# A change to a kernel

A Trainium2 kernel in raw Bass. Each change is traced through the code before it is run; then its result is given, and at the end why.

## The inputs

From the reference program:

~~~python
kernel_name = 'mk_gnn_preln_d2_gnn_r8_7d0ddf'
~~~

The reference program's inputs, by name, type and shape:

~~~text
x: float32 [1250, 1024]
src: int32 [41250]
dst: int32 [41250]
edge_type_2: int32 [41250]
L0_gnn_ln_weight: float32 [1024]
L0_gnn_W_rel: float32 [2, 1024, 286]
L0_gnn_W_root: float32 [1024, 286]
L0_gnn_conv_bias: float32 [286]
L0_gnn_wo_weight: float32 [286, 1024]
L1_gnn_W: float32 [1024, 1024]
L1_gnn_a: float32 [1, 2048]
~~~

## The kernel

This version passes the check below. Parts that the changes do not touch are left out, as marked.

~~~python
import math
import concourse.bass as bass
from concourse import mybir
from contextlib import ExitStack
def rgcn_gat_kernel(nc, x, src, dst, edge_type, ln_weight, w_rel, w_root, conv_bias, wo_weight, w_gat, a_gat, out):
    F32, R32, BF16, F16 = mybir.dt.float32, mybir.dt.float32r, mybir.dt.bfloat16, mybir.dt.float16
    I32, U16 = mybir.dt.int32, mybir.dt.uint16
    ALU, ACT, AX = mybir.AluOpType, mybir.ActivationFunctionType, mybir.AxisListType.X
    N, D = x.shape
    E = src.shape[0]
    RELS, _, F = w_rel.shape
    P = 128
    T = 125
    TILES = N // T
    KT = D // P
    CHUNKS = E // T
    CG = 3
    CP = CHUNKS // CG
    WD = 5
    PAIR = 2 * T
    WINDOWS = N // WD
    BLOCKS = RELS * TILES
    WC = BLOCKS * WD
    SLOTS = 2
    SRCS = 128
# ... lines 26 to 29 left out
    GW = 5
    NG = T // (GW * WD)
    GC = GW * WC
# ... lines 33 to 36 left out
    FT = 127
    FR = F - 2 * FT
# ... lines 39 to 41 left out
    FB = F + FH + 1
# ... lines 43 to 45 left out
    CB = T + 1
    ROUND = 12582912.0
    EPS_LN, EPS_T5, EPS_GAT, SLOPE = 1e-5, 1e-6, 1e-5, 0.1
# ... lines 49 to 51 left out
    def data(t):
        return t + 1 + CREDIT
    def room(t):
        return t + 1
    def room1(t):
        return t + 2
    def nth(t, g):
        return NG * t + g
    def done(n):
        return n + 1 + NG
    def place_in_ring(n):
        return n % (RING + MORE) if n >= RING + FIRST else n
    def buffer_free(n):
# ... lines 65 to 70 stand in the diff
        return 2 * t + h + 1
    def pieces(t):
        return ((0, HALF), (HALF, D)) if t < TILES - 1 else ((0, HALF), (HALF, HALF + HALF // 2), (HALF + HALF // 2, D))
# ... lines 74 to 86 left out
    ctx = ExitStack()
    with ctx:
        def sem(name):
            return ctx.enter_context(nc.semaphore(name))
        def sb(scope, name, shape, dt):
            return scope.enter_context(nc.sbuf_tensor(name, shape, dt))
# ... lines 93 to 99 stand in the diff
        mv = [sb(ctx, f"mv{b}", [T, 2], F32) for b in range(2)]
        ssq = [sb(ctx, f"ssq{b}", [T, 1], F32) for b in range(2)]
        dot = [sb(ctx, f"dot{b}", [T, 2], F32) for b in range(2)]
        logits = sb(ctx, "logits", [T, 2, TILES], F32)
        prep = ExitStack()
        edges_i = sb(prep, "edges_i", [CP, 3, CG, T], I32)
# ... lines 106 to 112 left out
        nothing = sb(prep, "nothing", [1, LISTED - E], F32)
# ... lines 114 to 122 left out
        adj0 = sb(zero_adj_of, "adj0", [T, BLOCKS, T], R32)
# ... lines 124 to 126 left out
        def lay(at, *rows):
            tensors = []
            for name, shape, dt in rows:
                place[name] = at
                with ExitStack() as here:
                    if at:
                        sb(here, f"below_{name}", [P, at // 2], BF16)
                    tensors.append(sb(here, name, shape, dt))
                at += -(-math.prod(shape[1:]) * (2 if dt in (BF16, F16, U16) else 4) // 32) * 32
            return tensors, at
# ... lines 137 to 139 left out
        pairs_of = lambda name, shape, dt: [(f"{name}{b}", shape, dt) for b in range(2)]
        small, at = lay(0, ("iota", [P, 2 * SRCS], F16), ("wkey", [P, 2, SLOTS * WINDOWS], F16), ("xkey", [T, 2, CHUNKS], F32), ("xlist", [T, CHUNKS], F32),
                        ("xiota", [T, GC], F16), ("xoff", [T, TILES * NG], F32), ("xhot", [T, XHOT], BF16), ("table", [1, 1], I32), ("ones_p", [P, 2], F32), ("found", [P, 1], F32), ("bias_b", [T, F], F32), ("root", [T, TILES, F], F32))
        iota, wkey, xkey, xlist, xiota, xoff, xhot, table, ones_p, found, bias_b, root = small
        (sum_16,), end1 = lay(place["xkey"], ("sum_16", [T, TILES, T], F16))
        (yT_hi2, yT_lo2), end3 = lay(place["xlist"], ("yT_hi2", [FT, len(FK), T], R32), ("yT_lo2", [FT, 2, T], R32))
        assert end3 <= place["xhot"]
        (ident_16,), end2 = lay(place["xhot"], ("ident_16", [P, P], F16))
        assert end1 <= place["xlist"] and end2 <= place["table"]
        xt, at = lay(at, *pairs_of("xt", [T, D], F32))
# ... lines 150 to 153 left out
        (wo_hi, wo_lo, wo_mix, wo_rest, yb, zb, eb, deg, yT_hi, yT_lo, adj_hi), end2 = lay(
            at, ("wo_hi", [FT, 2, D], R32), ("wo_lo", [FT, 2, D], R32), ("wo_mix", [3 * FR, D], R32), ("wo_rest", [3 * FR, D], F32), ("yb", [T, F + 2 * FR], F32), ("zb", [T, F], F32), ("eb", [T, F], F32),
            ("deg", [T, 2, RELS], F32), ("yT_hi", [FT, len(FK), T], R32), ("yT_lo", [FT, 2, T], R32), ("adj_hi", [T, BLOCKS, PAIR], R32))
        (h_hi, h_lo), h_end = lay(0, ("h_hi", [T, TILES, D], R32), ("h_lo", [T, TILES, D], R32))
        assert end1 <= h_end and end2 <= h_end
        (msg_hi, msg_lo), at = lay(h_end, ("msg_hi", [T, TILES, RELS, FP], R32), ("msg_lo", [T, TILES, RELS, F], R32))
        assert at - 8 * D >= place["msg_lo"] + 4 * 6 * RELS * F
        ahead, _ = lay(at - 8 * D, ("xt2", [T, D], F32), ("xt3", [T, D], F32))
# ... lines 162 to 165 left out
        (ring,), at = lay(at, ("ring", [P, RING, GW, HOT], BF16))
        assert end1 <= at
        (w_lo, ht0, ht1), _ = lay(at, ("w_lo", [P, KT, 2, FB], R32), *pairs_of("ht", [T, D], F32))
        ht = [ht0, ht1]
        (adj_lo,), lo_end = lay(at, ("adj_lo", [T, BLOCKS, PAIR], R32))
        (ring_more, adj_16), end2 = lay(at, ("ring_more", [P, MORE, GW, HOT], BF16), ("adj_16", [T, BLOCKS, PAIR], F16))
        late = [(f"wg{k}", [P, 2, D], R32) for k in range(4, KT)]
        (a_b, gT_hi1, gT_lo1, wg4, wg5, wg6, wg7, al_b, wg0, wg1, wg2, wg3), at = lay(
            h_end, ("a_b", [T, 2, D], F32), ("gT_hi1", [P, KT, T], R32), ("gT_lo1", [P, KT, T], R32), *late, ("al_b", [T, N], F32),
            *[(f"wg{k}", [P, 2, D], R32) for k in range(4)])
        wg = [wg0, wg1, wg2, wg3, wg4, wg5, wg6, wg7]
# ... lines 177 to 185 stand in the diff
        att, att_hi, att_lo, xr, hp = atts[0:2], atts[2:4], atts[4:6], [xr0, xr1], [hp0, hp1]
        al_at = h_end + 8192 + 2 * 4000 + 4 * 8192
        assert end1 <= al_at
        (em0, em1, rinv0, rinv1, asum0, asum1, some), end1 = lay(
            al_at + 5024, *pairs_of("em", [T, D], F32), *pairs_of("rinv", [T, 1], F32), *pairs_of("asum", [T, T], F32),
            ("some", [T, TILES // 2, T], F32))
        w_raw, wo_raw = over("w_lo", 0, "w_raw", [P, KT, 2, FB]), over("wo_lo", 0, "wo_raw", [FT, 2, D])
        wg_raw = [over(f"wg{k}", 4 * D, f"wg_raw{k}", [P, D]) for k in range(KT)]
        em, rinv, asum = [em0, em1], [rinv0, rinv1], [asum0, asum1]
        assert end1 <= at
        EARLY = TILES - 2
        ps = ctx.enter_context(nc.psum_tensor("ps", [P, 8, 512], F32))
        bank = lambda n, p, c: ps[0:p, n, 0:c]
# ... lines 199 to 202 left out
        def hots(n):
            at = place_in_ring(n)
            return (ring_first[:, n - RING] if RING <= n < RING + FIRST else ring[:, at] if at < RING else ring_more[:, at - RING])
        def counts_bank(n):
            return ps[0:T, n % 2, 0:GC].rearrange("p (n r d) -> p r n d", n=GW, d=WD)
        def columns(adj, b, g):
            first = T * b + GW * WD * g
            return adj[:, :, first:first + GW * WD].rearrange("p r (n d) -> p r n d", d=WD)
# ... lines 211 to 221 stand in the diff
        S["wraw_in"] = [sem(f"wraw_in{k}") for k in range(KT)]
        S["wo_in"] = [sem(f"wo_in{n}") for n in range(len(FK))]
        S["wg_in"] = [sem(f"wg_in{k}") for k in range(KT)]
        block = ctx.enter_context(nc.Block())
# ... lines 226 to 239 left out
        def _(sp):
            def move(to, source, signal, rows=T):
                for first, end in ((0, BAND), (BAND, rows)):
                    sp.dma_start(to[first:end], source[first:end]).then_inc(S[signal[0]][signal[1]], 16)
# ... lines 244 to 342 left out
            def store(t, b):
                for h, ends in enumerate(pieces(t)):
                    cut = slice(*ends)
                    sp.wait_ge(S["res_rdy"], half(t, h))
                    move(row(out, t)[:, cut], xr[b][:, cut], ("out_done", b))
            for b in range(2):
                sp.sem_inc(S["out_done"][b], 64)
# ... lines 350 to 358 left out
        def _(pool):
            G = nc.gpsimd
            pool.sem_inc(S["xh_rdy"], CREDIT)
            pool.sem_inc(S["asum_rdy"], CREDIT)
# ... lines 363 to 368 stand in the diff
            rounding = dict(allow_small_or_imprecise_dtypes=True)
            G.memset(ones[:], 1.0)
            G.iota(iota[:], [[1, SRCS], [0, SLOTS]], base=0, channel_multiplier=0, **rounding)
            def residual(t, b, d):
                pool.wait_ge(S["h1_rdy"], data(t))
                G.tensor_tensor(xt_of(t)[:], ht[b][:], xt_of(t)[:], ALU.add).then_inc(S["xh_rdy"], 1)
            def more_constants():
# ... lines 376 to 383 left out
                G.iota(woff[:], [[0, SLOTS], [-WC, WINDOWS]], base=0, **whole)
                G.iota(xiota[:], [[1, GC]], base=0, **whole)
                G.iota(xoff[:], [[-GC, TILES * NG]], base=0, **whole).then_inc(S["more_consts"], 1)
            def gather_windows():
                pool.wait_ge(S["span_rdy"], 1)
# ... lines 389 to 394 stand in the diff
            more_constants()
            pipeline((residual, 0), steps=(AHEAD, TILES - 2))
            gather_windows()
            pipeline((residual, 0), steps=(TILES - 2, TILES))
            def att_sum(t, b, d):
                whole = att0 if t == 0 else att[b]
                pool.wait_ge(S["att_p"], data(t))
                pool.wait_ge(S["r_ps"], room(t))
                pool.wait_ge(S["asum_rdy"], room1(t))
                G.tensor_tensor(some[:], whole[:, 0:5], whole[:, 5:10], ALU.add).then_inc(S["sum_step"], 1)
                pool.wait_ge(S["sum_step"], 3 * t + 1)
                G.tensor_tensor(some[:, 0:2], some[:, 0:2], some[:, 2:4], ALU.add).then_inc(S["sum_step"], 1)
                pool.wait_ge(S["sum_step"], 3 * t + 2)
                G.tensor_tensor(some[:, 0], some[:, 0], some[:, 1], ALU.add).then_inc(S["sum_step"], 1)
                pool.wait_ge(S["sum_step"], 3 * t + 3)
                G.tensor_tensor(asum[b][:], some[:, 0], some[:, 4], ALU.add).then_inc(S["asum_rdy"], 1)
            pipeline((att_sum, 0))
        @block.scalar
        def _(act):
            A = nc.scalar
# ... lines 415 to 417 left out
            act.sem_inc(S["el_rdy"], 2 * CREDIT)
            act.sem_inc(S["win_out"], NG)
# ... lines 420 to 424 left out
            def deviation(t, b):
                act.wait_ge(S["var_rdy"], data(t))
                A.activation(stats1[:, bass.ds(t, 1), 2], mv[b][:, 1:2], ACT.Sqrt,
                             bias=eps[0:T, 0:1]).then_inc(S["sd_rdy"], 1)
# ... lines 429 to 434 left out
            def mean_square(t, b):
# ... lines 436 to 439 left out
                A.activation(stats1[:, bass.ds(t, 1), 5], ssq[b][:], ACT.Sqrt,
                             bias=eps[0:T, 1:2], scale=1.0 / D).then_inc(S["rm_rdy"], 1)
# ... lines 442 to 502 left out
            def counts_evicted(t, b, g, usual=False):
# ... lines 504 to 508 left out
                if g == 0:
                    act.wait_ge(S["s_ps"], room(t))
                    if usual:
                        act.wait_ge(S["sum_16"], room(t))
                    else:
                        act.wait_ge(S["c_ps"], 3 * room(t))
                bank_of = counts_bank(NG * b + g)
                A.copy(columns(adj_hi, b, g), bank_of).then_inc(S["win_out"], 1)
                if usual:
                    act.wait_ge(S["win_out"], done(n))
                    whole = lambda adj: adj[:, :, T * b + GW * WD * g:T * b + GW * WD * (g + 1)]
                    A.copy(whole(adj_16), whole(adj_hi).bitcast(F32)).then_inc(S["win_16"], 1)
            def split_wo_of(n):
                    act.wait_ge(S["wo_in"][n], 32)
                    A.copy(wo_hi[:, n, :], wo_raw[:, n, :]).then_inc(S["wo_hi_rdy"], 1)
            def split_wo():
# ... lines 525 to 527 left out
                A.copy(wo_mix[:], wo_rest[:]).then_inc(S["wo_hi_rdy"], 1)
            def counts_out(t, b, d, parts=range(3)):
                for c in parts:
                    act.wait_ge(S["c_ps"], 3 * t + c + 1 + 3 * CREDIT)
                    n = min(4, TILES - 4 * c)
# ... lines 533 to 540 stand in the diff
                    act.wait_ge(S["o_ps"], room1(t))
                    to = yT_hi
                for n, (k, size) in enumerate(FK):
                    last = A.activation(to[0:size, n, :], ps[0:size, 5, n * T:(n + 1) * T], ACT.Copy, bias=-1.0)
                last.then_inc(S["yT_hi_rdy"], 1)
            act.sem_inc(S["c_used"], 2 * CREDIT)
            def load_wg(k):
                if k == 1:
                    act.wait_ge(S["sum_16"], data(TILES - 1))
                if k == 4:
                    act.wait_ge(S["s_ps"], data(TILES - 1))
                act.dma_start(wg_raw[k][:], w_gat[k * P:(k + 1) * P, :]).then_inc(S["wg_in"][k], 16)
            def split_gat_weights(ks):
                for k in ORDER[ks.start:ks.stop]:
                    act.wait_ge(S["wg_in"][k], 16)
                    A.copy(wg[k][:, 0], wg_raw[k][:]).then_inc(S["wg_hi_rdy"], 1)
# ... lines 557 to 559 left out
            def deviation2(t, b):
                act.wait_ge(S["mv2_rdy"], data(t))
                A.activation(stats2[:, bass.ds(t, 1), 0], mv[b][:, 1:2], ACT.Sqrt, bias=eps[0:T, 0:1]).then_inc(S["sd2_rdy"], 1)
            def norm2(t, b):
                act.wait_ge(S["rstd2_rdy"], data(t))
                A.activation(x1t[b][:], x1t[b][:], ACT.Relu, bias=stats2[:, bass.ds(t, 1), 1],
                             scale=stats2[:, bass.ds(t, 1), 0]).then_inc(S["g1_rdy"], 1)
            def transposed2(t, b, d):
                act.wait_ge(S["gT_ps"], data(t))
                act.wait_ge(S["h_ps"], room(t))
                for h in range(2):
# ... lines 571 to 577 stand in the diff
                    broadcast_out(t - 1, 1 - b, 2 + (1 - b))
            def broadcast_out(t, b, n):
                act.wait_ge(S["al_ps"], data(t))
                A.copy(al_b[:, bass.ds(t * T, T)], bank(n, T, T)).then_inc(S["al_rdy"], 1)
            def weighed(t, b, d):
                act.wait_ge(S["att_v"], data(t))
                A.activation(att[b][:], att[b][:], ACT.Exp, scale=-1.0).then_inc(S["att_e"], 1)
            def split_att(t, b, d):
                act.wait_ge(S["att_p"], data(t))
                act.wait_ge(S["p_ps"], half_room(t, 1))
                A.copy(att_hi[b][:], att[b][:]).then_inc(S["att_hi_rdy"], 1)
# ... lines 589 to 595 stand in the diff
            def second_layer():
                pipeline((normed2, 0), (lambda t, b, d: transposed2(t, b, d) if t >= 2 else None, 1), (projected, 2), steps=(2, TILES))
                transposed2(TILES - 1, 1, TILES // 2 - 1)
                back_to_exp()
                act.wait_ge(S["first_v"], 1)
                A.activation(att0[:, 0:EARLY], att0[:, 0:EARLY], ACT.Exp, scale=-1.0).then_inc(S["first_e"], 1)
                projected(TILES - 2, 0, TILES // 2 - 1)
                act.wait_ge(S["first_p"], 1)
                A.copy(att0_hi[:, 0:EARLY], att0[:, 0:EARLY]).then_inc(S["first_hi"], 1)
                projected(TILES - 1, 1, TILES // 2 - 1)
                act.wait_ge(S["att_v"], data(0))
                A.activation(att0[:, EARLY:TILES], att0[:, EARLY:TILES], ACT.Exp, scale=-1.0).then_inc(S["att_e"], 1)
                act.wait_ge(S["att_p"], data(0))
                A.copy(att0_hi[:, EARLY:TILES], att0[:, EARLY:TILES]).then_inc(S["att_hi_rdy"], 1)
                weighed(1, 1, 0)
                split_att(1, 1, 0)
                broadcast_out(TILES - 1, 1, 3)
                weighed(2, 0, 1)
                normalised(0, 0, 0)
# ... lines 615 to 621 stand in the diff
                def evicted(t, *groups):
                    for g in groups:
                        counts_evicted(t, t % 2, g, True)
# ... lines 625 to 701 left out
        def _(dve):
            V = nc.vector
            dve.sem_inc(S["hot_used"], NG)
# ... lines 705 to 712 stand in the diff
            links = [0]
            def link(instruction):
                links[0] += 1
# ... lines 716 to 776 left out
                V.tensor_scalar(table[:], bank(6, 1, 1), -1.0, float(E), ALU.mult, ALU.add).then_inc(S["table_rdy"], 1)
# ... lines 778 to 787 left out
                dve.sem_inc(S["ticks"], 1)
# ... lines 789 to 832 left out
            def rows_of(n):
                to = hots(n)
# ... lines 835 to 838 left out
                elif n >= 2 * (RING + MORE):
                    dve.wait_ge(S["hot_used"], buffer_free(n))
# ... lines 841 to 857 left out
            split_weights(range(2, KT))
            mean_square(0)
            variance(2, 0)
# ... lines 861 to 867 stand in the diff
            moments(4, 0, 2)
            messages(1, 1, 0)
            stage1(AHEAD, 5)
# ... lines 871 to 885 left out
            dve.wait_ge(S["table_rdy"], 1)
# ... lines 887 to 890 left out
            def all_counted(t, b, g):
# ... lines 892 to 897 left out
                if g == 0:
                    dve.wait_ge(S["c_ps"], 3 * room(t))
                V.tensor_tensor(columns(adj_lo, b, g), counts_bank(NG * b + g), columns(adj_hi, b, g).bitcast(F32), ALU.subtract).then_inc(S["win_lo"], 1)
            dve.sem_inc(S["sum_16"], CREDIT)
            def summed(t, b, d):
                mine = slice(T * b, T * (b + 1))
                dve.wait_ge(S["win_16"], done(nth(t, NG - 1)))
                dve.wait_ge(S["c_ps"], 3 * room1(t))
                V.tensor_tensor(sum_16[:], adj_16[:, 0:TILES, mine], adj_16[:, TILES:BLOCKS, mine], ALU.add).then_inc(S["sum_16"], 1)
            def split_wo():
                for n in range(2):
                    dve.wait_ge(S["wo_hi_rdy"], n + 1)
                    V.tensor_tensor(wo_lo[:, n, :], wo_raw[:, n, :], wo_hi[:, n, :].bitcast(F32),
                                    ALU.subtract).then_inc(S["wo_split"], 1)
                dve.wait_ge(S["wo_hi_rdy"], 3)
                middle = slice(FR, 2 * FR)
                V.tensor_tensor(wo_mix[middle, :], wo_rest[middle, :], wo_mix[middle, :].bitcast(F32), ALU.subtract).then_inc(S["wo_split"], 1)
            def z_of(t, b, d):
                dve.wait_ge(S["s_ps"], data(t))
                V.tensor_scalar(deg[:, 0], ps[0:T, 2:4, F], 1.0, None, ALU.max).then_inc(S["deg_rdy"], 1)
                dve.wait_ge(S["deg_rdy"], data(t))
                V.reciprocal(deg[:, 1], deg[:, 0]).then_inc(S["inv_rdy"], 1)
                dve.wait_ge(S["inv_rdy"], data(t))
# ... lines 921 to 934 stand in the diff
                    V.scalar_tensor_tensor(low[:, n, :], ps[0:FT, 5, n * T:(n + 1) * T], -1.0,
                                           high[:, n, :].bitcast(F32), ALU.add, ALU.subtract)
                lower = slice(2 * FR, 3 * FR)
                last = V.scalar_tensor_tensor(high[lower, 2, :], ps[lower, 5, 2 * T:3 * T], -1.0,
                                              high[lower, 2, :].bitcast(F32), ALU.add, ALU.subtract)
                last.then_inc(S["yT_lo_rdy"], 1)
            def output1(t, b, d):
                dve.wait_ge(S["o_ps"], data(t))
                dve.wait_ge(S["xb_in"][b], came(t, b))
                V.tensor_tensor(xt[b][:].rearrange("p (h n) -> p h n", h=2), ps[0:T, 6:8, :],
                                xt[b][:].rearrange("p (h n) -> p h n", h=2), ALU.add).then_inc(S["x1_rdy"], 1)
            def output_half(t, b, h):
# ... lines 947 to 952 left out
                V.tensor_tensor(xt[b][:, cut], ps[0:T, 6 + h, :], xt[b][:, cut], ALU.add).then_inc(S["x1_rdy" if h else "x1_half"], 1)
# ... lines 954 to 960 left out
            def variance2(t, b):
                dve.wait_ge(S["mv2_rdy"], room1(t))
                dve.wait_ge(S["x1_in"][b], came(t, b))
                bn_tile(x1t[b], t, "bn2_rdy")
                dve.wait_ge(S["bn2_rdy"], data(t))
                dve.sem_inc(S["ticks"], 1)
                V.bn_aggr(mv[b][:], bn[:]).then_inc(S["mv2_rdy"], 1)
            def deviation2(t, b):
                dve.wait_ge(S["sd2_rdy"], data(t))
                V.reciprocal(stats2[:, bass.ds(t, 1), 0], stats2[:, bass.ds(t, 1), 0]).then_inc(S["rs2_rdy"], 1)
                dve.wait_ge(S["rs2_rdy"], data(t))
                V.scalar_tensor_tensor(stats2[:, bass.ds(t, 1), 1], mv[b][:, 0:1], -1.0,
                                       stats2[:, bass.ds(t, 1), 0], ALU.mult, ALU.mult).then_inc(S["rstd2_rdy"], 1)
            def transposed2(t, b, d):
# ... lines 975 to 978 left out
                last.then_inc(S["gT_lo_rdy"], 1)
            def projected(t, b, d):
                dots(t, b)
                projected_low(t, b)
            def dots(t, b):
                dve.wait_ge(S["h_ps"], data(t))
# ... lines 985 to 996 stand in the diff
                hps = ps[0:T, 4 + 2 * b:6 + 2 * b, :]
                dve.wait_ge(S["h_act"], data(t))
                V.tensor_tensor(low, hps,
                                h_hi[:, bass.ds(t, 1), :].bitcast(F32).rearrange("p o (h n) -> p (o h) n", h=2), ALU.subtract).then_inc(S["h_dve"], 1)
            def first_scores(lo, hi, u, n, v):
                V.tensor_tensor(att0[:, lo:hi], al_b[:, 0:T].unsqueeze(1).broadcast_to([T, hi - lo, T]),
                                logits[:, 1, lo:hi].unsqueeze(2).broadcast_to([T, hi - lo, T]), ALU.add).then_inc(S[u], 1)
                dve.wait_ge(S[u], n)
                V.scalar_tensor_tensor(att0[:, lo:hi], att0[:, lo:hi], SLOPE, att0[:, lo:hi], ALU.mult, ALU.max).then_inc(S[v], 1)
            def first_weights(lo, hi, e, n, p):
                dve.wait_ge(S[e], n)
                V.scalar_tensor_tensor(att0[:, lo:hi], att0[:, lo:hi], FINITE, counts[:, lo:hi, 0:T], ALU.min, ALU.mult).then_inc(S[p], 1)
            def first_low(lo, hi, split, m):
                dve.wait_ge(S[split], m)
                return V.tensor_tensor(att0_lo[:, lo:hi], att0[:, lo:hi], att0_hi[:, lo:hi].bitcast(F32), ALU.subtract)
            def added(t, b):
                if t >= 3:
                    dve.wait_ge(S["att_lo_rdy"], room(t))
                    dve.wait_ge(S["asum_rdy"], room(t))
                dve.wait_ge(S["al_rdy"], data(t))
                V.tensor_tensor(att[b][:], al_b[:, bass.ds(t * T, T)].unsqueeze(1).broadcast_to([T, TILES, T]),
                                logits[:, 1, :].unsqueeze(2).broadcast_to([T, TILES, T]), ALU.add).then_inc(S["att_u"], 1)
            def sloped(t, b):
                dve.wait_ge(S["att_u"], data(t))
                V.scalar_tensor_tensor(att[b][:], att[b][:], SLOPE, att[b][:], ALU.mult, ALU.max).then_inc(S["att_v"], 1)
            def counted_in(t, b):
                dve.wait_ge(S["att_e"], data(t))
                V.scalar_tensor_tensor(att[b][:], att[b][:], FINITE, counts[:, :, bass.ds(t * T, T)], ALU.min, ALU.mult).then_inc(S["att_p"], 1)
            def low_part(t, b):
                dve.wait_ge(S["att_hi_rdy"], data(t))
                V.tensor_tensor(att_lo[b][:], att[b][:], att_hi[b][:].bitcast(F32), ALU.subtract).then_inc(S["att_lo_rdy"], 1)
            def scores(t, b, d):
                added(t, b)
                sloped(t, b)
            def weights(t, b, d):
                counted_in(t, b)
# ... lines 1033 to 1039 stand in the diff
                for h, ends in enumerate(pieces(t)):
                    cut = slice(*ends)
                    dve.wait_ge(S["p_ps"], half(t, h))
                    V.tensor_scalar(hp[b][:, cut], heads(b, h, ends), rinv[b][:, 0:1], 0.0, ALU.mult, ALU.max).then_inc(S["m_rdy"], 1)
                    dve.wait_ge(S["m_rdy"], half(t, h))
                    dve.wait_ge(S["xr_in"][b], came(t, b))
                    V.scalar_tensor_tensor(xr[b][:, cut], hp[b][:, cut], -1.0, xr[b][:, cut], ALU.add, ALU.add).then_inc(S["rr_rdy"], 1)
                    dve.wait_ge(S["rr_rdy"], half(t, h))
                    dve.wait_ge(S["el_rdy"], half(t, h))
                    V.scalar_tensor_tensor(xr[b][:, cut], em[b][:, cut], 1.0, xr[b][:, cut], ALU.min, ALU.add).then_inc(S["res_rdy"], 1)
            def second_layer():
# ... lines 1051 to 1055 left out
                dve.wait_ge(S["logit_rdy"], data(TILES - 3))
# ... lines 1057 to 1060 left out
                first_low(0, EARLY, "first_hi", 1).then_inc(S["first_lo"], 1)
                dots(TILES - 1, 1)
                dve.wait_ge(S["logit_rdy"], data(TILES - 1))
# ... lines 1064 to 1068 left out
                first_low(EARLY, TILES, "att_hi_rdy", data(0)).then_inc(S["att_lo_rdy"], 1)
# ... lines 1070 to 1074 left out
                pipeline((scores, 0), (weights, 1), (result, 2), steps=(3, TILES + 1))
            with dve.If_eq(flag, 0):
                tile = lambda t: (t, t % 2, t // 2)
                def rows(t, *groups):
# ... lines 1079 to 1085 stand in the diff
                y_of(*tile(0))
                summed(*tile(1))
                split_wo()
# ... lines 1089 to 1128 left out
                dve.sem_inc(S["hot_used"], TILES * NG)
# ... lines 1130 to 1138 left out
                dve.sem_inc(S["sum_16"], TILES)
# ... lines 1140 to 1152 left out
        def _(pe):
            M = nc.tensor
            for n in ("hT_ps", "g_ps", "s_ps", "yT_ps", "o_ps", "gT_ps", "h_ps", "al_ps", "r_ps"):
                pe.sem_inc(S[n], CREDIT)
            pe.sem_inc(S["p_ps"], 2 * CREDIT)
            pe.sem_inc(S["c_ps"], 3 * CREDIT)
# ... lines 1159 to 1172 left out
            def windows_transposed():
                pe.wait_ge(S["win_in"], 32)
                for j in range(SLOTS):
                    for h in range(2):
                        at = j * WINDOWS + h * T
# ... lines 1178 to 1196 left out
            def products_of(t, k):
# ... lines 1198 to 1200 left out
                to, hi, lo = [bank(2 + 2 * t + n, T, FB) for n in range(2)], hT_hi[t][:, k, :], hT_lo[t][:, k, :]
# ... lines 1202 to 1263 left out
            last_products()
            pe.wait_ge(S["table_rdy"], 1)
            flag = beyond_flag(pe)
# ... lines 1267 to 1273 stand in the diff
                n = nth(t, g)
                pe.wait_ge(S["win_out"], bank_free(n))
                pe.wait_ge(S["win_lo"], bank_free(n))
                to, srcs, wide = ps[0:T, (NG * b + g) % 2, 0:GC], xhot[:, GC:GC + T], xhot[:, 0:GC]
                pe.wait_ge(S["x_ready"], n * CHUNKS + 1)
                M.matmul(to, srcs, wide, start=True, stop=False, skip_group_check=True).then_inc(S["x_used"], 1)
                with pe.Fori(1, CHUNKS) as k:
                    pe.wait_ge(S["x_ready"], n * CHUNKS + k + 1)
                    M.matmul(to, srcs, wide, start=False, stop=True, skip_group_check=True).then_inc(S["x_used"], 1)
            def rest_too(first, *groups):
                pe.wait_ge(S["win_lo"], first)
                for to, lhsT, rhs in groups:
                    M.matmul(to, lhsT, rhs, start=False, stop=True, skip_group_check=True)
            def summed(r, more=False, some=range(TILES)):
                def relation(t, b, d):
# ... lines 1289 to 1295 stand in the diff
                        pe.wait_ge(S["zz_rdy"], room1(t))
                    for s in some:
                        if not more and t == 0 and r == 0 and s == TILES - 1:
                            pe.wait_ge(S["g_dve"], data(s))
                        lhsT = adj_hi[:, r * TILES + s, mine] if more or t > 0 else adj0[:, r * TILES + s, :]
# ... lines 1301 to 1308 left out
                    if r == RELS - 1 and some[-1] == TILES - 1:
                        last.then_inc(S["s_ps"], 1)
                return relation
            def counts_transposed(more, parts=range(3)):
                def tile(t, b, d):
                    mine = slice(T * b, T * (b + 1))
                    for c in parts:
# ... lines 1316 to 1323 stand in the diff
                            pe.wait_ge(S["yT_lo_rdy"], room1(t))
# ... lines 1325 to 1335 stand in the diff
                            for r in range(RELS):
                                if r == RELS - 1 and s == some[-1]:
                                    rest_too(done(nth(t, NG - 1)), *[(to[v], adj_lo[:, q * TILES + v, mine], ident_r[0:T, 0:CB])
                                                                    for v in some for q in range(RELS)])
                                last = M.matmul(to[s], adj_hi[:, r * TILES + s, mine], ident_r[0:T, 0:CB], start=(s == some[0] and r == 0),
                                                stop=(r == RELS - 1), skip_group_check=True)
                        last.then_inc(S["c_ps"], 1)
                return tile
            def y_transposed(t, b, d):
                pe.wait_ge(S["y_rdy"], data(t))
# ... lines 1346 to 1349 left out
                last.then_inc(S["yT_ps"], 1)
            def output1(h, halves=False):
                def part(t, b, d):
                    if h == 0:
                        pe.wait_ge(S["yT_lo_rdy"], data(t))
# ... lines 1355 to 1360 left out
                    to = ps[0:T, 6 + h, :]
# ... lines 1362 to 1372 left out
            def transposed2(t, b, d):
                pe.wait_ge(S["g1_rdy"], data(t))
                pe.wait_ge(S["gT_lo_rdy"], room1(t))
# ... lines 1376 to 1378 left out
            def products2(t, b, d):
                pe.wait_ge(S["gT_lo_rdy"], data(t))
                pe.wait_ge(S["h_dve"], room(t))
                if t < 2:
                    pe.wait_ge(S["x1_rdy"], data(TILES - 2 + t))
                for n, k in enumerate(ORDER):
                    if t == 0:
                        pe.wait_ge(S["wg_rdy"], n + 1)
                    for h in range(2):
                        cut = slice(HALF * h, HALF * (h + 1))
                        to, hi, lo = ps[0:T, 4 + 2 * b + h, :], gT_hi[b][:, k, :], gT_lo[b][:, k, :]
                        M.matmul(to, hi, wg[k][:, 0, cut], start=n == 0, stop=False)
                        M.matmul(to, hi, wg[k][:, 1, cut], start=False, stop=False)
                        last = M.matmul(to, lo, wg[k][:, 0, cut], start=False, stop=n == KT - 1)
                last.then_inc(S["h_ps"], 1)
# ... lines 1394 to 1406 stand in the diff
                M.matmul(to, hi[:, s, :], h_hi[:, s, cut], start=s == 0, stop=False)
                M.matmul(to, hi[:, s, :], h_lo[:, s, cut], start=False, stop=False)
                return M.matmul(to, lo[:, s, :], h_hi[:, s, cut], start=False, stop=s == TILES - 1)
            def gathered(t, b, d):
                if t == 0:
                    return
                pe.wait_ge(S["att_lo_rdy"], data(t))
                for h, ends in enumerate(pieces(t)):
# ... lines 1415 to 1417 left out
                    last.then_inc(S["p_ps"], 1)
                    if h == 0:
                        row_sum(t, b)
            def second_layer():
                pipeline((lambda t, b, d: transposed2(t, b, d) if t >= 2 else None, 1), (products2, 2))
                pe.wait_ge(S["h_dve"], data(TILES - 2))
                pe.wait_ge(S["first_lo"], 1)
# ... lines 1425 to 1436 left out
            with pe.If_eq(flag, 0):
                pe.sem_inc(S["hot_used"], NG)
# ... lines 1439 to 1441 left out
                half = TILES // 2
# ... lines 1443 to 1514 left out
~~~

## The check

Each version is built for the chip and then run in the instruction-level simulator with its race detector on. The run must end, and the outputs must be finite and agree with the reference within bounds. A version can fail by a data race, a semaphore race, a deadlock, NaN or inf, wrong values, a read of memory that it has not written, or a refusal by the build. The simulator fills memory that was never written with NaN and refuses most reads of bytes that still belong to an earlier tile.

## Change 1, to the kernel above

~~~diff
--- before.py
+++ after.py
@@ -65,6 +65,8 @@
         return done(n - RING - MORE)
     def bank_free(n):
         return done(n - 2)
+    def dots_done(t):
+        return 2 * t + 2
     def half(t, h):
         return 2 * t + h + 1 + 2 * CREDIT
     def half_room(t, h):
@@ -93,7 +95,7 @@
         ident = sb(ctx, "ident", [P, P], F32)
         ident_r = sb(ctx, "ident_r", [P, P], R32)
         ones = sb(ctx, "ones", [T, TILES * RELS], F32)
-        eps = sb(ctx, "eps", [P, 2], F32)
+        eps = sb(ctx, "eps", [P, 3], F32)
         stats1 = sb(ctx, "stats1", [T, TILES, 6], F32)
         stats2 = sb(ctx, "stats2", [T, TILES, 2], F32)
         bn = sb(ctx, "bn", [T, 2, 6], F32)
@@ -177,9 +179,9 @@
         assert at >= lo_end and at >= end2
         (att0, att0_hi, att0_lo), end1 = lay(at, ("first_att", [T, TILES, T], F32), ("first_att_hi", [T, TILES, T], R32),
                                              ("first_att_lo", [T, TILES, T], R32))
-        (x1t0, x1t1, gT_hi0, gT_lo0, diag0, diag1), _ = lay(
-            at, *pairs_of("x1t", [T, D], F32), ("gT_hi0", [P, KT, T], R32), ("gT_lo0", [P, KT, T], R32), *pairs_of("diag", [T, T], F32))
-        x1t, gT_hi, gT_lo, diag = [x1t0, x1t1], [gT_hi0, gT_hi1], [gT_lo0, gT_lo1], [diag0, diag1]
+        (x1t0, x1t1, gT_hi0, gT_lo0), _ = lay(
+            at, *pairs_of("x1t", [T, D], F32), ("gT_hi0", [P, KT, T], R32), ("gT_lo0", [P, KT, T], R32))
+        x1t, gT_hi, gT_lo = [x1t0, x1t1], [gT_hi0, gT_hi1], [gT_lo0, gT_lo1]
         (*atts, xr0, xr1, hp0, hp1), end1 = lay(
             h_end, *pairs_of("att", [T, TILES, T], F32), *pairs_of("att_hi", [T, TILES, T], R32), *pairs_of("att_lo", [T, TILES, T], R32),
             *pairs_of("xr", [T, D], F32), *pairs_of("hp", [T, D], F32))
@@ -211,11 +213,11 @@
         names = """edges_in lnw_in lnw_ps w_split h1_rdy bias_in g_ps wo_split xh_rdy x1_rdy o_ps wg_rdy a_in gT_ps h_dve
             res_rdy zeros consts more_consts sd_rdy ssq_rdy rm_rdy hT_hi_rdy g_act win_out c_used e_rdy yT_hi_rdy
             g1_rdy gT_hi_rdy h_act att_e att_hi_rdy m_rdy asum_rdy sum_step el_rdy r_ps msgpad var_rdy rstd_rdy hT_ps wraw_hi rms_rdy
-            table_rdy x_used hot_used s_ps c_ps wo_hi_rdy z_rdy yT_ps rs2_rdy sd2_rdy wg_hi_rdy rstd2_rdy h_ps
+            table_rdy x_used hot_used s_ps c_ps wo_hi_rdy yT_ps rs2_rdy sd2_rdy wg_hi_rdy rstd2_rdy h_ps
             al_ps al_rdy att_v att_p p_ps rinv_rdy bn_rdy rs_rdy hT_lo_rdy g_dve win_lo deg_rdy inv_rdy
             z1_rdy zz_rdy y_rdy yT_lo_rdy bn2_rdy mv2_rdy gT_lo_rdy att_u att_lo_rdy den_rdy rr_rdy dchain
             last_in list_rdy list_out spans_out xlist_in picks_rdy rows_rdy span_rdy win_in wkeyp_rdy found_rdy total_rdy win_16 sum_16 zero_used zero_out x1_half o_half hot_ready x_ready dot_rdy
-            half_hT half_hi half_lo diag_rdy logit_rdy first_u first_v first_e first_p first_hi first_lo""".split() + ["ticks"]
+            bias_rdy ident_rdy half_hT half_hi half_lo logit_rdy first_u first_v first_e first_p first_hi first_lo sum_rdy""".split() + ["ticks"]
         S = {n: sem(n) for n in names}
         for n in ("x_in", "x_ahead", "xh_out", "xh_ahead", "xb_in", "x1_in", "xr_in", "x1_out", "out_done"):
             S[n] = [sem(f"{n}{b}") for b in range(2)]
@@ -363,6 +365,7 @@
             G.memset(ident[:], 0.0).then_inc(S["zeros"], 1)
             G.memset(eps[:, 0:1], EPS_LN)
             G.memset(eps[:, 1:2], EPS_T5)
+            G.memset(eps[:, 2:3], -1.0)
             pool.wait_ge(S["zeros"], 1)
             G.affine_select(out=ident[:], in_=ident[:], compare_op=ALU.not_equal, fill=1.0, base=0,
                             pattern=[[-1, P]], channel_multiplier=1).then_inc(S["consts"], 1)
@@ -389,6 +392,8 @@
                 pool.wait_ge(S["spans_out"], 16)
                 for h in range(2):
                     G.indirect_dma_start(win[:, h, :], None, spans_dram[:], bass.IndirectOffsetOnAxis(span_of[:, h:h + 1], 0)).then_inc(S["win_in"], 16)
+            pool.wait_ge(S["bias_in"], 16)
+            G.tensor_scalar(bias_b[:], bias_b[:], 1.0, None, ALU.add).then_inc(S["bias_rdy"], 1)
             pool.wait_ge(S["w_split"], KT - 1)
             for t in range(AHEAD):
                 residual(t, t % 2, t // 2)
@@ -533,8 +538,8 @@
                     A.copy(counts[:, bass.ds(t, 1), 4 * T * c:4 * T * c + n * T].rearrange("p o (n s) -> p (o n) s", s=T),
                            ps[0:T, 4 + c % 2, 0:n * CB].rearrange("p (n s) -> p n s", s=CB)[:, :, 0:T]).then_inc(S["c_used"], 1)
             def elu(t, b, d):
-                act.wait_ge(S["z_rdy"], data(t))
-                A.activation(eb[:], eb[:], ACT.Exp).then_inc(S["e_rdy"], 1)
+                act.wait_ge(S["zz_rdy"], data(t))
+                A.activation(eb[:], zb[:], ACT.Exp, bias=eps[0:T, 2:3]).then_inc(S["e_rdy"], 1)
             def y_split(t, b, d, to=None):
                 act.wait_ge(S["yT_ps"], data(t))
                 if to is None:
@@ -571,7 +576,7 @@
                     last = A.copy(gT_hi[b][:, 4 * h:4 * h + 4, :], tp_bank(h))
                 last.then_inc(S["gT_hi_rdy"], 1)
             def projected(t, b, d):
-                act.wait_ge(S["diag_rdy"], data(t))
+                act.wait_ge(S["dot_rdy"], dots_done(t))
                 A.copy(h_hi[:, bass.ds(t, 1), :].rearrange("p o (h n) -> p (o h) n", h=2),
                        ps[0:T, 4 + 2 * b:6 + 2 * b, :]).then_inc(S["h_act"], 1)
                 if not (t == 0):
@@ -589,7 +594,10 @@
             def normalised(t, b, d):
                 act.wait_ge(S["rinv_rdy"], data(t))
                 for h, (first, end) in enumerate(pieces(t)):
-                    act.wait_ge(S["m_rdy"], half(t, h))
+                    if t == TILES - 1:
+                        act.wait_ge(S["p_ps"], half(t, h))
+                    else:
+                        act.wait_ge(S["m_rdy"], half(t, h))
                     act.wait_ge(S["res_rdy"], half_room(t, min(h, 1)))
                     A.activation(em[b][:, first:end], heads(b, h, (first, end)), ACT.Exp,
                                  scale=rinv[b][:, 0:1]).then_inc(S["el_rdy"], 1)
@@ -615,7 +623,7 @@
                 pipeline((weighed, 0), (split_att, 1), (normalised, 2), steps=(3, TILES + 1))
             with act.If_eq(flag, 0):
                 act.wait_ge(S["g_ps"], data(TILES - 1))
-                A.copy(ident_16[:], ident[:])
+                A.copy(ident_16[:], ident[:]).then_inc(S["ident_rdy"], 1)
                 act.sem_inc(S["win_out"], NG)
                 act.sem_inc(S["win_16"], NG)
                 tile = lambda t: (t, t % 2, t // 2)
@@ -705,8 +713,8 @@
             dve.sem_inc(S["win_lo"], NG)
             dve.sem_inc(S["x_used"], 1)
             for n in ("bn_rdy", "var_rdy", "rs_rdy", "rstd_rdy", "rms_rdy", "hT_lo_rdy", "g_dve", "deg_rdy", "inv_rdy", "z1_rdy",
-                      "zz_rdy", "z_rdy", "y_rdy", "yT_lo_rdy", "x1_rdy", "bn2_rdy", "mv2_rdy", "rs2_rdy", "rstd2_rdy", "gT_lo_rdy", "h_dve",
-                      "att_u", "att_v", "att_p", "att_lo_rdy", "den_rdy", "rinv_rdy", "logit_rdy", "diag_rdy"):
+                      "zz_rdy", "y_rdy", "yT_lo_rdy", "x1_rdy", "bn2_rdy", "mv2_rdy", "rs2_rdy", "rstd2_rdy", "gT_lo_rdy", "h_dve",
+                      "att_u", "att_v", "att_p", "att_lo_rdy", "den_rdy", "rinv_rdy", "logit_rdy"):
                 dve.sem_inc(S[n], CREDIT)
             for n in ("m_rdy", "rr_rdy", "res_rdy"):
                 dve.sem_inc(S[n], 2 * CREDIT)
@@ -861,7 +869,7 @@
             mean_square(1)
             deviation(2, 0)
             moments(3, 1, 1)
-            dve.wait_ge(S["bias_in"], 16)
+            dve.wait_ge(S["bias_rdy"], 1)
             messages(0, 0, 0)
             low_parts(2, 0)
             mean_square(2)
@@ -921,14 +929,12 @@
                 V.scalar_tensor_tensor(zb[:], bank(2, T, F), deg[:, 1, 0:1], root[:, bass.ds(t, 1), :], ALU.mult, ALU.add).then_inc(S["z1_rdy"], 1)
                 dve.wait_ge(S["z1_rdy"], data(t))
                 V.scalar_tensor_tensor(zb[:], bank(3, T, F), deg[:, 1, 1:2], zb[:], ALU.mult, ALU.add).then_inc(S["zz_rdy"], 1)
-                dve.wait_ge(S["zz_rdy"], data(t))
-                V.tensor_scalar(eb[:], zb[:], 0.0, None, ALU.min).then_inc(S["z_rdy"], 1)
             def y_of(t, b, d):
                 dve.wait_ge(S["e_rdy"], data(t))
-                V.scalar_tensor_tensor(yb[:, 0:F], zb[:], 0.0, eb[:], ALU.max, ALU.add)
+                V.scalar_tensor_tensor(yb[:, 0:F], eb[:], 1.0, zb[:], ALU.min, ALU.max)
                 again = lambda ap: ap[:, 2 * FT:F].unsqueeze(1).broadcast_to([T, 2, FR])
-                V.scalar_tensor_tensor(yb[:, F:F + 2 * FR].rearrange("p (j f) -> p j f", j=2), again(zb), 0.0, again(eb),
-                                       ALU.max, ALU.add).then_inc(S["y_rdy"], 1)
+                V.scalar_tensor_tensor(yb[:, F:F + 2 * FR].rearrange("p (j f) -> p j f", j=2), again(eb), 1.0, again(zb),
+                                       ALU.min, ALU.max).then_inc(S["y_rdy"], 1)
             def y_split(t, b, d, high=yT_hi, low=yT_lo):
                 dve.wait_ge(S["yT_hi_rdy"], data(t))
                 for n in range(2):
@@ -985,12 +991,11 @@
                 dve.wait_ge(S["a_in"], 32)
                 halves = lambda ap: ap.rearrange("p (h n) -> p h n", h=2)
                 hps = ps[0:T, 4 + 2 * b:6 + 2 * b, :]
+                dve.wait_ge(S["al_ps"], room(t))
                 for s in range(2):
                     V.tensor_tensor_reduce(out=halves(h_lo[:, TILES - 1, :]), in0=hps, in1=halves(a_b[:, s, :]), scale=1.0, scalar=0.0,
                                                   op0=ALU.mult, op1=ALU.add, accum_out=dot[b][:, s:s + 1]).then_inc(S["dot_rdy"], 1)
                     dve.wait_ge(S["dot_rdy"], 2 * t + s + 1)
-                dve.wait_ge(S["al_ps"], room(t))
-                V.tensor_scalar(diag[b][:], ident[0:T, 0:T], dot[b][:, 0:1], None, ALU.mult).then_inc(S["diag_rdy"], 1)
                 V.tensor_copy(logits[:, :, bass.ds(t, 1)], dot[b][:].unsqueeze(2)).then_inc(S["logit_rdy"], 1)
             def projected_low(t, b):
                 low = h_lo[:, bass.ds(t, 1), :].rearrange("p o (h n) -> p (o h) n", h=2)
@@ -1033,7 +1038,9 @@
                 low_part(t, b)
             def result(t, b, d):
                 dve.wait_ge(S["r_ps"], data(t))
-                V.tensor_scalar(rinv[b][:], ps[0:T, b, 0:1], EPS_GAT, None, ALU.add).then_inc(S["den_rdy"], 1)
+                V.tensor_reduce(rinv[b][:], ps[0:T, b, 0:T], AX, ALU.add).then_inc(S["sum_rdy"], 1)
+                dve.wait_ge(S["sum_rdy"], t + 1)
+                V.tensor_scalar(rinv[b][:], rinv[b][:], EPS_GAT, None, ALU.add).then_inc(S["den_rdy"], 1)
                 dve.wait_ge(S["den_rdy"], data(t))
                 V.reciprocal(rinv[b][:], rinv[b][:]).then_inc(S["rinv_rdy"], 1)
                 dve.wait_ge(S["rinv_rdy"], data(t))
@@ -1079,7 +1086,9 @@
                     if t < TILES:
                         for g in groups:
                             rows_of(nth(t, g))
-                dve.sem_inc(S["sum_16"], 1)
+                dve.wait_ge(S["zero_out"], NG)
+                both = adj0[:].bitcast(F32)
+                V.tensor_tensor(sum_16[:], both[:, 0:TILES], both[:, TILES:BLOCKS], ALU.add).then_inc(S["sum_16"], 1)
                 rows(2, 0, 1, 2, 3)
                 z_of(*tile(0))
                 rows(2, 4)
@@ -1267,7 +1276,10 @@
             def counted(t, *groups):
                 for g in groups:
                     n = nth(t, g)
-                    pe.wait_ge(S["win_out"], bank_free(n))
+                    if n < NG + 2:
+                        pe.wait_ge(S["zero_out"], n - 1)
+                    else:
+                        pe.wait_ge(S["win_out"], bank_free(n))
                     pe.wait_ge(S["hot_ready"], n + 1)
                     windows_counted(n).then_inc(S["hot_used"], 1)
             def all_counted(t, b, g):
@@ -1289,7 +1301,10 @@
                     mine = slice(T * b, T * (b + 1))
                     counts_in = done(nth(t, NG - 1))
                     if r == 0:
-                        pe.wait_ge(S["win_out"], counts_in)
+                        if more or t > 0:
+                            pe.wait_ge(S["win_out"], counts_in)
+                        else:
+                            pe.wait_ge(S["zero_out"], NG)
                         pe.wait_ge(S["z1_rdy"], room1(t))
                         pe.wait_ge(S["g_dve"], data(TILES - 1 if more else TILES - 2))
                     else:
@@ -1316,8 +1331,10 @@
                         if c == 0:
                             if more:
                                 pe.wait_ge(S["win_out"], done(nth(t, NG - 1)))
-                            elif t > 0:
+                            else:
                                 pe.wait_ge(S["sum_16"], data(t))
+                                if t == 0:
+                                    pe.wait_ge(S["ident_rdy"], 1)
                         if c != 1:
                             pe.wait_ge(S["c_used"], 3 * t + c // 2 + 3 * CREDIT)
                         else:
@@ -1325,11 +1342,6 @@
                         some = range(4 * c, min(4 * c + 4, TILES))
                         to = {s: ps[0:T, 4 + c % 2, (s % 4) * CB:(s % 4 + 1) * CB] for s in some}
                         for s in some:
-                            if not more and t == 0:
-                                for r in range(RELS):
-                                    last = M.matmul(to[s], adj0[:, r * TILES + s, :], ident_r[0:T, 0:CB], start=(s == some[0] and r == 0),
-                                                    stop=(r == RELS - 1), skip_group_check=True)
-                                continue
                             if not more:
                                 last = M.matmul(to[s], sum_16[:, s, :], ident_16[0:T, 0:CB], start=s == some[0], stop=True, skip_group_check=True)
                                 continue
@@ -1394,13 +1406,13 @@
                 if t > 0:
                     broadcast(t - 1, 1 - b, 2 + (1 - b))
             def broadcast(t, b, n):
-                pe.wait_ge(S["diag_rdy"], data(t))
+                pe.wait_ge(S["dot_rdy"], dots_done(t))
                 pe.wait_ge(S["al_rdy"], room(t))
-                M.matmul(bank(n, T, T), ones[:, 0:1].broadcast_to([T, T]), diag[b][:], start=True, stop=True).then_inc(S["al_ps"], 1)
+                M.transpose(bank(n, T, T), dot[b][:, 0:1].broadcast_to([T, T]), ident[0:T, 0:T]).then_inc(S["al_ps"], 1)
             def row_sum(t, b):
                 pe.wait_ge(S["asum_rdy"], data(t))
                 pe.wait_ge(S["rinv_rdy"], room(t))
-                M.matmul(ps[0:T, b, 0:2], asum[b][:], ones[:, 0:2], start=True, stop=True).then_inc(S["r_ps"], 1)
+                M.transpose(ps[0:T, b, 0:T], asum[b][:], ident[0:T, 0:T]).then_inc(S["r_ps"], 1)
             def weighted(b, hi, lo, s, h, ends):
                 cut = slice(*ends)
                 to = heads(b, h, ends)
~~~

### Trace

1. Hunks in order.
   - `dots_done(t)` = 2t+2.
   - `eps` grows to three columns.
   - `diag0/1` leave the layout.
   - Semaphores `z_rdy` and `diag_rdy` go; `bias_rdy`, `ident_rdy` and `sum_rdy` come.
   - Pool fills `eps[:, 2:3]` with -1 and adds 1 to `bias_b`.
   - `elu` reads `zb` with bias -1.
   - `projected` (ScalarE) waits on `dot_rdy`.
   - `normalised` waits on `p_ps` for the last tile.
   - The `ident_16` copy signals.
   - The VectorE credits and bias wait change; `z_of` loses its min; `y_of` uses min then max.
   - `dots` waits on `al_ps` earlier and drops `diag`.
   - `result` reduces a row of PSUM bank b.
   - `sum_16` for tile 0 is now computed from `adj0`.
   - PE waits on `zero_out`; the tile 0 counts use `sum_16`; `broadcast` and `row_sum` become transposes.

2. `eps` and the Pool lines. The new memset stands beside the two others, before the `affine_select` that raises `consts`. Each Pool core handles its own partitions in order, and the instruction completes when all eight cores are done, so `consts` also covers column 2. Growth is 4 bytes a partition and two 500-byte tensors leave another layout, so space is no issue.

3. Bias. Pool waits `bias_in` 16, adds 1.0 in place and raises `bias_rdy`; VectorE waits `bias_rdy` 1 before `messages(0, 0, 0)`. Could Pool stall behind the bias load? The load's issuing lines are left out. The old code already needed that load before the first messages. No printed line makes the load depend on a residual.

4. ELU algebra. If `zb` now holds z+1, `eb` = exp(zb-1) = exp(z), and y = max(min(exp z, 1), z+1). For z = 2 this gives max(1, 3) = 3 = elu+1. For z = -1 it gives max(0.368, 0) = 0.368 = elu+1. `y_split` still takes away 1, so values agree. In the algebra an overflowing exp is cut by the min.

5. Hazards on `eb` and `zb`. ScalarE writes `eb` for tile t after `zz_rdy` data(t). VectorE issues `y_of(t-1)` before `z_of(t)`, since both use the single `zb`, and its queue is strict FIFO. `y_of(t)` waits `e_rdy`, so ScalarE's read of `zb` ends before `z_of(t+1)`. This closes.

6. `dot_rdy`. It carries no credit: VectorE itself waits 2t+s+1, hence 1 and 2 for tile 0, and 19 and 20 for tile 9. `dots_done` gives 2 and 20, so ScalarE copies banks 4+2b and 5+2b only after both reductions have read them. VectorE's next read of those banks waits `h_act`. The exclusion on the banks is kept.

7. `dot` reuse and the broadcast. PE reads `dot[b]` after `dots_done(t)`. `dots(t)` now waits `al_ps` room(t) before writing it, which with credit 2 means the broadcast of t-2 is done. That broadcast is issued with the products of t-1, ahead of the products of t, so no cycle forms. The transpose gives out[i,j] = dot[j], the same as ones.T @ diag. Operands and output are all fp32, with SBUF in and PSUM out.

8. `row_sum`. out[i,j] = asum[j,i]; `tensor_reduce` over the free axis gives the sum over j, as before. `sum_rdy` waits t+1 without credit and is raised once per `result`, in tile order. `rinv_rdy` room(t) guards the bank's reuse. Whether anything else lies in columns 2 to 124 of banks 0 and 1 at that time rests on `heads`, which is left out.

9. Tile 0 counts. NG = 125/25 = 5. VectorE waits `zero_out` 5, adds the two relation halves of `adj0` into `sum_16` and raises it to 1+CREDIT = data(0), for which PE waits; `ident_rdy` 1 covers `ident_16`. The sums are small integers, exact in fp16. `summed(1)` waits `c_ps` 3*room1(1) = 9, which is 6 credits plus the three parts of tile 0, so `sum_16` is not overwritten early.

10. `counted`. The first n are 5 and 6, which wait `zero_out` 4 and 5, meaning windows 3 and 4 of tile 0 are out. That matches `bank_free`, which waits for n-2. From n = 7 `win_out` is used as before. PE's `summed` for tile 0 waits `zero_out` 5 before reading `adj0`. These close.

11. `normalised`, middle tile, say t = 5. ScalarE waits `m_rdy` half(5,h), raised by VectorE's `V.tensor_scalar(hp[b][:, cut], heads(b, h, ends), ...)`. So VectorE's PSUM read of the piece has finished before ScalarE's `A.activation(em..., heads(b, h, (first, end)), ACT.Exp)` reads the same piece.

12. `normalised`, t = 9, b = 1. ScalarE waits `rinv_rdy` data(9), `p_ps` half(9,0), then `res_rdy` half_room(9,0), which concerns an earlier user of `em`. VectorE waits `rinv_rdy` data(9) and `p_ps` half(9,0), then reads the same `heads(1, 0, ...)`. Does anything order the two reads? `el_rdy` is awaited only after VectorE's read has been issued, and ScalarE no longer waits `m_rdy`. No wait orders them.

13. Do they overlap in time? For piece 0 `p_ps` comes before `row_sum`, and hence before the `rinv_rdy` increment. Both engines are therefore released by `rinv_rdy` once ScalarE's older work is done. Each then streams the same columns of one bank.

14. Is a read against a read harmful? The Trainium skill's PSUM page says it is. VectorE and ScalarE on one bank and quadrant at once raise a collision, reads against reads included, and the readers mostly get wrong data. The code treats it so elsewhere: ScalarE's copy in `projected` needs no result of `dots`, yet waits for its reads to end. Whether the simulator counts two reads is not printed, so this is likely rather than certain.

15. Weighing. The algebra, the tile 0 counts, the transposes and the semaphore totals hold on the printed lines. What remains is the last tile, where ScalarE and VectorE read one PSUM piece with the ordering `m_rdy` wait removed. The forecast is a PSUM bank conflict there, reported as a race. A pass remains possible if two reads are not counted.

Verdict before the run: it fails with a data race (chance of passing: 42 in 100).

### Result

The version failed with a data race.

~~~text
PsumBankConflict: PSUM bank conflict (core 0): DVE READ(ps) and the earlier Activation READ(ps) both use PSUM bank 6, partitions 0-31, and nothing orders them: the earlier instruction is Activation instruction #371 and engine DVE is only synchronized with Activation instructions through #370.
Prior Instruction I-1802 : ACT Activation wait:S[res_rdy]>=19 out=[dt.float32@em1_set:[[1024, 125], [1, 512]]] in=[dt.float32@ps_set+3072:[[4096, 125], [1, 512]], 0, dt.float32@rinv1_set:[[1, 125], [1, 1]], 0] func=ActivationFunctionType.Exp  update:S[el_rdy]++1
Current Instruction I-4097 : DVE TensorScalarPtr wait:S[p_ps]>=23 out=[dt.float32@hp1_set:[[1024, 125], [1, 512]]] in=[dt.float32@ps_set+3072:[[4096, 125], [1, 512]], dt.float32@rinv1_set:[[1, 125], [1, 1]], 0] op0=AluOpType.mult reverse0=False op1=AluOpType.max reverse1=False apply_transpose=False is_tensor_scalar_addr=False is_scalar_tensor_tensor=False is_tensor_tensor_scan=False negate_second_output=False  update:S[m_rdy]++1
~~~

## Trying a fix

Step 12 found this fault. Bank 6 is piece 0 of the last tile, b = 1: `rinv1`, `em1` and `hp1` are its operands. ScalarE's #371 waits `res_rdy` 19, VectorE's read waits `p_ps` 23, which is half(9, 0), and `m_rdy` no longer orders the two.

~~~diff
--- before.py
+++ after.py
@@ -595,8 +595,5 @@
                 act.wait_ge(S["rinv_rdy"], data(t))
                 for h, (first, end) in enumerate(pieces(t)):
-                    if t == TILES - 1:
-                        act.wait_ge(S["p_ps"], half(t, h))
-                    else:
-                        act.wait_ge(S["m_rdy"], half(t, h))
+                    act.wait_ge(S["m_rdy"], half(t, h))
                     act.wait_ge(S["res_rdy"], half_room(t, min(h, 1)))
                     A.activation(em[b][:, first:end], heads(b, h, (first, end)), ACT.Exp,
~~~

For every piece of every tile ScalarE again reads only after VectorE's `m_rdy` increment, which follows `p_ps` and the end of VectorE's read. VectorE awaits `el_rdy` only after raising `m_rdy`, so no cycle forms. The last tile is late in the run, so most of the change has already passed the race detector. What remains is the final values, chiefly the ELU shift, and likely any left-out line that touches the altered semaphores. Chance of passing: 88 in 100.

The patched version passed the check.

The patched version passed, which bears out the forecast; it was not run on a chip. The patch cures the fault: `m_rdy` again puts ScalarE's read of each piece after VectorE's. It gives up one hunk of the change, the early start of ScalarE's exp on the last tile, and keeps the rest. The pass covers the other hunks together, none of them tested alone.

## Why change 1 failed

The rule comes from the message and the Trainium skill's PSUM page: two engines on one bank and quadrant need an order, reads against reads included. Before the change, `act.wait_ge(S["m_rdy"], half(t, h))` gave that order for every tile, although ScalarE does not use `hp`. By that page a chip that overlaps the two reads raises `PSUM_COLLISION`, and colliding readers mostly get wrong data; not run there.

The trace in hindsight. The trace's forecast was right. Steps 12 and 14 decided it, and both hold. The doubt in steps 14 and 15, whether two reads count, is settled by the message: both sides are READ. Step 8 rested on the left-out `heads`, step 3 on the left-out bias load, and step 5 on the mostly left-out order of `y_of` and `z_of`. The patched version keeps all three as they are and passed the check.

To carry over. When a wait that looks like mere data flow is swapped for an earlier one, check whether it also kept two engines' accesses to one PSUM bank and quadrant apart, whether they read or write; here `m_rdy` kept two reads apart.
